# Two-layer cross-attention with top-32 selection, expert routing and self-attention

A Trainium2 kernel in raw Bass, and a series of changes to it. Each change is traced through the code, then its result is given.

The host code sorts every step of the computation into one timetable with a list per engine, and each engine walks its list in tick order. Projections of queries and keys are split by Pool into three bf16 parts, stored to DRAM as stacked rows, and loaded again by the sync queue as 48-row operands for the score matmuls. A first pass over the scores (`n0`, `c1`) gives a shift per query, which `rows_in` writes into rows 48 to 50 of the query tile, where it meets rows of ones in the key tile. The second pass (`s_0`, `s_1`, `s_z`) goes through the two `wide` PSUM buffers to the exponentials and on to the `pv` matmuls. Semaphores order the steps, most of them with values that come from the timetable, and a `Queue` object drops a wait that its engine has already passed.

## The inputs

The reference program's inputs, by name, type and shape:

~~~text
x: float32 [16, 256, 128]
ctx_1024: float32 [16, 1601, 128]
g_xattn: float32 [2]
g_ffn: float32 [2]
L0_xattn_Wq: float32 [128, 128]
L0_xattn_bq: float32 [128]
L0_xattn_Wk: float32 [128, 128]
L0_xattn_bk: float32 [128]
L0_xattn_Wv: float32 [128, 128]
L0_xattn_bv: float32 [128]
L0_xattn_Wo: float32 [128, 128]
L0_xattn_bo: float32 [128]
L0_ffn_W1: float32 [8, 128, 512]
L0_ffn_b1: float32 [8, 512]
L0_ffn_W2: float32 [8, 512, 128]
L0_ffn_b2: float32 [8, 128]
L0_ffn_Wr: float32 [128, 8]
L0_ffn_br: float32 [8]
L1_xattn_Wq: float32 [128, 128]
L1_xattn_bq: float32 [128]
L1_xattn_Wk: float32 [128, 128]
L1_xattn_bk: float32 [128]
L1_xattn_Wv: float32 [128, 128]
L1_xattn_bv: float32 [128]
L1_xattn_Wo: float32 [128, 128]
L1_xattn_bo: float32 [128]
L1_ffn_W_qkv: float32 [128, 384]
L1_ffn_b_qkv: float32 [384]
L1_ffn_W_gate: float32 [128, 8]
L1_ffn_b_gate: float32 [8]
L1_ffn_W_experts: float32 [8, 128, 128]
L1_ffn_b_experts: float32 [8, 128]
~~~

## The kernel

This version passes the check below. Parts that the changes do not touch are left out, as marked.

~~~python
import numpy as np
import concourse.bass as bass
import concourse.mybir as mybir
from concourse.alu_op_type import AluOpType as ALU
from contextlib import ExitStack
F32 = mybir.dt.float32
BF16 = mybir.dt.bfloat16
U32 = mybir.dt.uint32
I32 = mybir.dt.int32
ACT = mybir.ActivationFunctionType
AX = mybir.AxisListType
B, S, D = 16, 256, 128
NK = 1601
H, HD = 16, 8
P = 128
QT = S // P
G, HG = 4, 4
E, FF = 8, 512
PT = FF // P
TOPK = 32
NC = -(-NK // P)
KC = 24
KCUT = [round(c * NK / KC) for c in range(KC + 1)]
BANK = 512
SCALE = float(1.0 / np.sqrt(HD))
EPS = 1e-5
NEG = -3.0e38
STEEP = 2.0 ** 66
GUARD = 60.0 / SCALE
ROUND = 2.0 ** -21
KPART = (0, 0, 0, 1, 1, 2)
QPART = (0, 1, 2, 0, 1, 0)
NT = len(KPART)
ROWS = NT * HD
ROWX = ROWS + 3
NG = B * G
KB = 4
QBUF = (2, 3)
SLOT = 32
BATCH = G * SLOT
# ... lines 41 to 43 left out
def chunk(n, c):
    return min(P, n - c * P)
def flat(x):
    return x[:, :, :].rearrange("p t d -> p (t d)")
SIGNAL = dict(
# ... lines 49 to 65 left out
ORDER = dict(
# ... lines 67 to 75 left out
RANK = {e: {name: n for n, name in enumerate(names)} for e, names in ORDER.items()}
class Timetable:
    def __init__(self):
        self.steps = {e: [] for e in ORDER}
        self.small = set()
        self.value, self.rings = {}, {}
    def put(self, engine, tick, name, *key):
        self.steps[engine].append((tick, RANK[engine][name], key, name))
        return tick
    def small_tick(self, tick):
        while tick in self.small:
            tick += 1
        self.small.add(tick)
        return tick
    def settle(self):
        for engine, steps in self.steps.items():
            steps.sort(key=lambda s: (s[0], s[1], s[2]))
            total = {}
            for tick, _, key, name in steps:
                if name in SIGNAL:
                    sem, n = SIGNAL[name]
                    total[sem] = total.get(sem, 0) + n
                    assert (name, key) not in self.value, (name, key)
                    self.value[name, key] = total[sem]
    def number(self, engine, ring, names):
        taken = [(name, key) for _, _, key, name in self.steps[engine] if name in names]
        self.rings[ring] = {x: n for n, x in enumerate(taken)}
        return taken
    def after(self, name, *key):
        return self.value[name, key]
    def before(self, name, *key):
        return self.value[name, key] - SIGNAL[name][1]
    def turn(self, ring, name, *key):
        return self.rings[ring][name, key]
def timetable():
    T = Timetable()
    put = T.put
    def norm(kind, b, at):
        put("dve", at, "ln_stats", kind, b)
        put("dve", at + 1, "ln_aggr", kind, b)
        put("pool", at + 1, "ln_pow", kind, b)
        put("dve", at + 3, "ln_scale", kind, b)
        s = T.small_tick(at + 4)
        put("pe", s, "ln_turn", kind, b)
        put("act", s + 1, "ln_copy", kind, b)
        return s + 2
    def split(at, name, *key):
        put("pool", at, "split", name, *key)
        put("sp", at + 2, "split_out", name, *key)
    def rows(l, g, at):
        s = T.small_tick(at)
        put("pe", s, "row_turn", l, g)
        put("act", s + 1, "row_minus", l, g)
        put("pool", s + 2, "shift", l, g)
        put("sp", s + 3, "rows_out", l, g)
        put("sp", s + 5, "rows_in", l, g)
    def weighed(l, g, at):
        put("act", at, "att_copy", l, g)
        s = T.small_tick(at + 1)
        put("pe", s, "u_turn", l, g)
        put("dve", s + 1, "o_norm", l, g)
        return s + 2
    def project(l, b, at):
        s = T.small_tick(at)
        put("pe", s, "o_turn", l, b)
        put("act", s + 1, "o_copy", l, b)
        s = T.small_tick(s + 2)
        put("pe", s, "o_proj", l, b)
        return put("dve", s + 1, "x_add", "01"[l], b) + 1
# ... lines 145 to 172 left out
    for g in range(NG):
        b, j = divmod(g, G)
        at = SLOT * g + SCAN0
        put("sp", at - 10, "q_in", 0, g)
        for hh in range(HG):
            put("sp", at + 8 * hh - 8, "k_scan", 0, g, hh)
            for n in range(8):
                put("pe", at + 8 * hh + n, "n0", g, hh, n)
                put("dve", at + 8 * hh + n + 1, "n0_max", g, hh, n)
        put("dve", at + SLOT + 1, "n0_all", g)
        rows(0, g, at + SLOT + 2)
        at = SLOT * g + ATT0
        for c in range(NC):
            t = at + (c * 11 + 6) // NC
            if c % KB == 0:
                put("sp", t - 5, "k_att", 0, g, c // KB)
            put("pe", t, "s_0", g, c)
            put("act", t, "exp_0", g, c)
            put("pe", t + 1, "pv", 0, g, c)
        done = weighed(0, g, at + 11)
        if j < G - 1:
            continue
        at = project(0, b, done)
# ... lines 196 to 287 left out
    def __init__(self, engine):
        self.engine, self.known = engine, {}
    def wait_ge(self, sem, value):
        if self.known.get(sem.num, 0) < value:
            self.known[sem.num] = value
            self.engine.wait_ge(sem, value)
class Memory:
    pass
def build(nc, a, out):
    T = timetable()
# ... lines 298 to 301 left out
    DRAIN = dict(w_k="w_k_out", w_v="w_v_out", w_q="w_q_out", u_q="u_q_out", z_qk="z_qk_out", v_w1="v_gelu",
# ... lines 303 to 309 left out
    EXP = {"pv_z": lambda g, c: ("exp_z", (g, c)), "pv": lambda l, g, c: ("exp_%d" % l, (g, c))}
# ... lines 311 to 316 left out
    T.number("pool", "split", ("split",))
    k_atts, ctxs = (T.number("sp", n, (n,)) for n in ("k_att", "ctx_in"))
    smalls = T.number("pe", "small", ("b_o", "ln_turn", "row_turn", "u_turn", "o_turn", "o_proj", "route", "v_w2", "z_v",
                                      "flag"))
    ctx = ExitStack()
    with ctx, nc.allow_non_contiguous_dma(reason="small strided parts of weights and biases"):
        def sb(name, shape, dt=F32):
            return ctx.enter_context(nc.sbuf_tensor(name, shape, dt))
        def psum(name, n):
            return ctx.enter_context(nc.psum_tensor(name, [P, n], F32))
        def dram(name, shape, dt=F32):
            return nc.dram_tensor(name, shape, dt).ap()
# ... lines 329 to 339 left out
        b_o = [m.b_rows[64:65, l * D:(l + 1) * D] for l in range(2)]
        b_v2 = m.b_rows[64:65, 2 * D:3 * D]
        b_route = dict(v=m.b_rows[64:65, 3 * D:3 * D + E], z=m.b_rows[64:65, 3 * D + E:3 * D + 2 * E])
        w_route = dict(v=m.w_r, z=m.w_g)
        m.ctxT = sb("ctxT", [P, NK])
        m.v = [[sb(f"v{l}_{n}", [P, NC, H, HD + 1]) for n in range(2)] for l in range(2)]
        m.v2 = sb("v2", [P, QT, H, HD + 1])
        m.x = [sb(f"x{n}", [P, QT, D]) for n in range(5)]
        m.split = [(sb(f"split_f{n}", [P, BANK]), sb(f"split_b{n}", [P, 3, BANK], BF16)) for n in range(2)]
        m.q = [[sb(f"q{l}_{n}", [64, HG, S], BF16) for n in range(QBUF[l])] for l in range(2)]
        m.k_scan = [[sb(f"k_scan{l}_{n}", [ROWS, NK], BF16) for n in range(2)] for l in range(2)]
        m.k_att = [sb(f"k_att{n}", [64, HG, KB * P], BF16) for n in range(3)]
        m.kq_self = [(sb(f"k_self{n}", [64, HG, S], BF16), sb(f"q_self{n}", [64, HG, S], BF16)) for n in range(2)]
        m.s = [sb(f"s{n}", [P, NK]) for n in range(4)]
        m.cand = [sb(f"cand{n}", [P, KC, 8]) for n in range(2)]
        m.left = sb("left", [P, KC, 8])
        m.top, m.top_again = sb("top", [P, TOPK // 8 - 2, 8]), sb("top_again", [P, TOPK // 8 - 2, 8])
        m.ends = [sb(f"ends{n}", [P, HG * QT, 2, 8]) for n in range(2)]
        m.eighth, m.flag = sb("eighth", [P, 1]), [sb(f"flag{n}", [P, QT]) for n in range(2)]
        m.many, m.size, m.th = sb("many", [1, 1], I32), sb("size", [P, HG * QT]), sb("th", [P, HG * QT])
        m.part = sb("part", [P, HG * QT, 4])
        m.mx = [sb("mx0", [P, HG * QT]), m.th, sb("mx2", [P, HG * QT])]
# ... lines 362 to 379 left out
        wide = [psum(f"wide{n}", 2 * BANK) for n in range(2)]
        score = [psum(f"score{n}", BANK) for n in range(2)]
        att, small = psum("att", BANK), psum("small", BANK)
        d.k_stack = [dram(f"k_stack{l}", (B, NT, HD, H, NK), BF16) for l in range(2)]
# ... lines 384 to 386 left out
        def semaphore(name):
            return ctx.enter_context(nc.semaphore(name))
        m.sem = {name: semaphore(name) for name in sorted({s for s, _ in SIGNAL.values()})}
        sem = m.sem
        cand_done, ranked, redo = semaphore("cand_done"), semaphore("ranked"), semaphore("redo")
        consts, filled, m.set_up = semaphore("consts_done"), semaphore("ones_filled"), semaphore("zeros_set")
        sem["z_summed"] = semaphore("z_summed")
        prep_in, weights_in = semaphore("prep_weights_in"), semaphore("weights_in")
        x_in = [semaphore(f"x_in{n}") for n in range(5)]
        ctx_in, x_out = semaphore("ctx_in"), semaphore("x_out")
        split_out = [semaphore(f"split_out{n}") for n in range(2)]
        q_in = [[semaphore(f"q{l}_in{n}") for n in range(QBUF[l])] for l in range(2)]
        k_scan_in = [[semaphore(f"k_scan{l}_in{n}") for n in range(2)] for l in range(2)]
        rows_out = [semaphore(f"rows{l}_out") for l in range(3)]
        k_att_in = [semaphore(f"k_att_in{n}") for n in range(3)]
        kq_in = [semaphore(f"kq_self_in{n}") for n in range(2)]
# ... lines 403 to 425 left out
        ALL_PREP, ALL_LOADS = 16 * len(prep_loads), 16 * len(loads)
# ... lines 427 to 446 left out
        def stored(name, key):
            n = turn("split", "split", name, *key)
            return split_out[n % 2], 96 * (n // 2 + 1)
        def scan_tile(g, n):
            return HG * QT * g + n
        STAGES = dict(w=0, v=0, u=1, z=1)
        many_reg = nc.vector.alloc_register("many_reg")
        with nc.Block() as block:
            @block.tensor
            def _(tensor):
                q = Queue(tensor)
                def fill(name, *key):
                    n = turn("wide", name, *key)
                    if n >= 2:
                        q.wait_ge(sem["wide_done"], n - 1)
                    return wide[n % 2]
                def claim(name, *key):
                    n = turn("small", name, *key)
                    if n:
                        drain, of = small_drain(*smalls[n - 1])
                        if drain == "route_best":
                            q.wait_ge(sem["routed"], before(drain, *of) + 1)
                        elif drain == "check":
                            q.wait_ge(sem["checked"], before(drain, *of) + 1)
                        else:
                            q.wait_ge(sem[SIGNAL[drain][0]], after(drain, *of))
                    return small
                def turned(ps, src):
                    for t in range(QT):
                        r = tensor.transpose(ps[:, t * P:(t + 1) * P], src(t), m.ident[:, :])
                    r.then_inc(sem["small_full"], 1)
# ... lines 478 to 480 left out
                for tick, _, key, name in T.steps["pe"]:
                    if name == "b_o":
# ... lines 483 to 486 left out
                        tensor.matmul(ps[64:65, l * D:(l + 1) * D], m.b_v[:, l:l + 1], m.w_oT[:, l, :],
                                      start=True, stop=True, tile_position=(0, 64)).then_inc(sem["small_full"], 1)
                    elif name == "w_k":
                        l, b, k = key
# ... lines 491 to 493 left out
                        tensor.matmul(ps[:, 0:n], m.w_kT[:, l, :], m.ctxT[:, a0:a0 + n],
                                      start=True, stop=True).then_inc(sem["wide_full"], 1)
                    elif name == "w_v":
                        l, b, k = key
                        ps = fill(name, *key)
                        for n, c in enumerate(range(4 * k, min(4 * k + 4, NC))):
                            kc = chunk(NK, c)
                            r = tensor.matmul(ps[0:kc, n * D:(n + 1) * D], m.ctxT[:, c * P:c * P + kc], m.w_vT[:, l, :],
                                              start=True, stop=True)
                        r.then_inc(sem["wide_full"], 1)
                    elif name == "ln_turn":
# ... lines 505 to 508 left out
                    elif name in ("w_q", "u_q", "z_qk"):
# ... lines 510 to 512 left out
                        w = m.w_qkv[:, key[1], :] if kind == "z" else m.w_qT[:, STAGES[kind], :]
                        tensor.matmul(ps[:, 0:S], w, m.xnT[kind][:, :], start=True,
                                      stop=True).then_inc(sem["wide_full"], 1)
                    elif name == "n0":
                        g, hh, n = key
                        i = turn("score", name, *key)
                        if n == 0:
                            kn = HG * g + hh
                            q.wait_ge(k_scan_in[0][kn % 2], 16 * (kn // 2 + 1))
                            q.wait_ge(q_in[0][g % QBUF[0]], 32 * (g // QBUF[0]) + 16)
                        if i >= 2:
                            q.wait_ge(sem["score_max"], i - 1)
                        qt, c = divmod(n, 4)
                        a0, wd = c * BANK, min(BANK, NK - c * BANK)
                        tensor.matmul(score[i % 2][:, 0:wd], m.q[0][g % QBUF[0]][0:ROWS, hh, qt * P:(qt + 1) * P],
                                      m.k_scan[0][(HG * g + hh) % 2][:, a0:a0 + wd],
                                      start=True, stop=True).then_inc(sem["score_full"], 1)
                    elif name == "c1":
                        g, n, c = key
                        hh, qt = divmod(n, QT)
                        ps = fill(name, *key)
                        if qt == 0 and c == 0:
                            kn = HG * g + hh
                            q.wait_ge(k_scan_in[1][kn % 2], 16 * (kn // 2 + 1))
                            q.wait_ge(q_in[1][g % QBUF[1]], 32 * (g // QBUF[1]) + 16)
                        a0, wd = c * 2 * BANK, min(2 * BANK, NK - c * 2 * BANK)
                        for x in range(0, wd, BANK):
                            n0, n1 = x, min(x + BANK, wd)
                            r = tensor.matmul(ps[:, n0:n1], m.q[1][g % QBUF[1]][0:ROWS, hh, qt * P:(qt + 1) * P],
                                              m.k_scan[1][(HG * g + hh) % 2][:, a0 + n0:a0 + n1], start=True, stop=True)
                        r.then_inc(sem["wide_full"], 1)
                    elif name == "row_turn":
                        l, g = key
                        ps = claim(name, *key)
                        if l == 0:
                            q.wait_ge(sem["n0_ready"], after("n0_all", g))
                        elif l == 1:
                            q.wait_ge(sem["least_done"], after("least", g))
                        else:
                            q.wait_ge(sem["score_max"], after("z_max", g, HG - 1))
                        tensor.transpose(ps[0:8, 0:P], m.mx[l][:, :], m.ident[:, :]).then_inc(sem["small_full"], 1)
                    elif name in ("s_0", "s_1"):
                        l, (g, c) = int(name[2]), key
                        kc, kn = chunk(NK, c), turn("k_att", "k_att", l, g, c // KB)
                        rows, landed = m.q[l][g % QBUF[l]], q_in[l][g % QBUF[l]]
                        ps = fill(name, *key)
                        if c % KB == 0:
                            q.wait_ge(k_att_in[kn % 3], 16 * (kn // 3 + 1))
                        if c == 0:
                            q.wait_ge(landed, 32 * (g // QBUF[l] + 1))
                        c0 = c % KB * P
                        for j in range(HG):
                            r = tensor.matmul(ps[0:kc, j * S:(j + 1) * S], m.k_att[kn % 3][0:ROWX, j, c0:c0 + kc],
                                              rows[0:ROWX, j, :], start=(j % 2 == 0), stop=(l == 0),
                                              skip_group_check=True)
                        r.then_inc(sem["wide_full"], 1)
                    elif name == "s_z":
                        g, c = key
                        k_self, q_self = m.kq_self[g % 2]
                        ps = fill(name, *key)
                        if c == 0:
                            q.wait_ge(kq_in[g % 2], 48 * (g // 2 + 1))
                        for j in range(HG):
                            r = tensor.matmul(ps[:, j * S:(j + 1) * S], k_self[0:ROWX, j, c * P:(c + 1) * P],
                                              q_self[0:ROWX, j, :], start=(j % 2 == 0), stop=True, skip_group_check=True)
                        r.then_inc(sem["wide_full"], 1)
                    elif name == "cut_add":
                        g, c = key
                        kc, n = chunk(NK, c), turn("below", "cut", *key)
                        ps = wide[turn("wide", "s_1", *key) % 2]
                        q.wait_ge(sem["cut_done"], n + 1)
                        for x in range(0, HG * S, BANK):
                            r = tensor.matmul(ps[0:kc, x:x + BANK], m.minus_ident[0:kc, 0:kc],
                                              m.below[n % 2][0:kc, x:x + BANK], start=False, stop=True,
                                              skip_group_check=True)
                        r.then_inc(sem["cut_added"], 1)
                    elif name in ("pv", "pv_z"):
                        n = turn("pv", name, *key)
                        if name == "pv":
                            l, g, c = key
                            b, j0 = divmod(g, G)
                            kc, end, v = chunk(NK, c), c == NC - 1, m.v[l][b % 2]
                            q.wait_ge(sem["wide_done"], after("w_v_out", l, b, c // 4))
                            q.wait_ge(sem["wide_done"], after("exp_%d" % l, g, c))
                        else:
                            l, (g, c) = 2, key
                            b, j0 = divmod(g, G)
                            kc, end, v = P, c == QT - 1, m.v2
                            q.wait_ge(sem["turned"], after("z_v_out", b))
                            q.wait_ge(sem["wide_done"], after("exp_z", g, c))
# ... lines 603 to 688 left out
                    elif name == "flag":
# ... lines 690 to 692 left out
                        tensor.matmul(ps[0:1, 0:QT], m.ones_col[:, :], m.flag[(HG * g + pair) % 2][:, :],
                                      start=True, stop=True).then_inc(sem["small_full"], 1)
            @block.scalar
            def _(scalar):
                q = Queue(scalar)
                def full(name, *key):
                    n = turn("wide", name, *key)
                    q.wait_ge(sem["wide_full"], n + 1)
                    return wide[n % 2]
                def prob(name, *key):
                    n = turn("prob", name, *key)
                    if n >= 3:
                        q.wait_ge(sem["pv_done"], n - 2)
                    return m.prob[n % 3]
                for tick, _, key, name in T.steps["act"]:
# ... lines 708 to 726 left out
                    elif name == "w_v_out":
                        l, b, k = key
                        cs = range(4 * k, min(4 * k + 4, NC))
                        ps, kc = full("w_v", *key), chunk(NK, cs[-1])
                        q.wait_ge(filled, 4)
                        if b >= 2:
                            q.wait_ge(sem["pv_done"], after("pv", l, G * (b - 2) + G - 1, NC - 1))
                        scalar.activation(m.v[l][b % 2][0:kc, cs[0]:cs[-1] + 1, :, 0:HD],
                                          ps[0:kc, 0:len(cs) * D].rearrange("p (c h j) -> p c h j", h=H, j=HD),
# ... lines 736 to 750 left out
                    elif name == "z_v_out":
                        b, = key
                        q.wait_ge(sem["small_full"], after("z_v", b))
                        q.wait_ge(filled, 5)
                        if b:
                            q.wait_ge(sem["pv_done"], after("pv_z", G * b - 1, QT - 1))
# ... lines 757 to 805 left out
                    elif name in ("exp_0", "exp_1", "exp_z"):
# ... lines 807 to 810 left out
                        if name == "exp_1":
                            q.wait_ge(sem["cut_added"], after("cut_add", *key))
                        scalar.activation(pr[0:kc, :], ps[0:kc, :], ACT.Exp, scale=SCALE).then_inc(sem["wide_done"], 1)
                    elif name == "att_copy":
                        l, g = key
# ... lines 816 to 818 left out
                        else:
                            q.wait_ge(sem["pv_done"], after("pv", l, g, NC - 1))
                        if n:
                            q.wait_ge(sem["small_full"], after("u_turn", *copies[n - 1][1]))
                        scalar.activation(m.u[:, :], att[:, 0:S], ACT.Copy).then_inc(sem["att_out"], 1)
            @block.vector
            def _(vector):
# ... lines 826 to 882 left out
                for tick, _, key, name in T.steps["dve"]:
# ... lines 884 to 952 left out
                    elif name == "check":
# ... lines 954 to 961 left out
                        with vector.If(vector.snap(many_reg, min_val=0, max_val=P) > 0):
                            vector.sem_clear(redo)
                            steps = 0
                            for n in range(QT):
# ... lines 966 to 968 left out
                                for i in range(TOPK // 8):
# ... lines 970 to 975 left out
                                    vector.wait_ge(redo, steps)
                        vector.nop(nofuse=True).then_inc(sem["checked"], 1)
                    elif name == "least":
                        g, = key
# ... lines 980 to 1103 left out
                    elif name == "z_add":
# ... lines 1105 to 1111 left out
                        for e in range(E):
                            w = r.one[:, t, e:e + 1]
                            if e == 0:
                                i = vector.tensor_scalar(r.acc[:, t, :], y[:, 0:D], w, None, ALU.mult)
                            else:
                                q.wait_ge(sem["z_added"], done + e)
                                i = vector.scalar_tensor_tensor(r.acc[:, t, :], y[:, e * D:(e + 1) * D], w, r.acc[:, t, :],
                                                                ALU.mult, ALU.add)
                            i.then_inc(sem["z_added"], 1)
            @block.gpsimd
            def _(gpsimd):
                q = Queue(gpsimd)
                gpsimd.memset(m.ident[:, :], 0.0).then_inc(m.set_up, 1)
                gpsimd.memset(m.minus_ident[:, :], 0.0).then_inc(m.set_up, 1)
                gpsimd.memset(m.ones_rows[:, :], 1.0)
                gpsimd.memset(m.ones_col[:, :], 1.0)
                gpsimd.memset(m.half[:, :], -0.5).then_inc(m.set_up, 1)
                q.wait_ge(m.set_up, 3)
                gpsimd.affine_select(out=m.minus_ident[:, :], in_=m.minus_ident[:, :], compare_op=ALU.not_equal, fill=-1.0,
                                     base=0, pattern=[[-1, P]], channel_multiplier=1)
                gpsimd.affine_select(out=m.ident[:, :], in_=m.ident[:, :], compare_op=ALU.not_equal, fill=1.0,
                                     base=0, pattern=[[-1, P]], channel_multiplier=1).then_inc(consts, 1)
                for n in range(2):
                    gpsimd.memset(m.v[0][n][:, :, :, :], 1.0).then_inc(filled, 1)
                for n in range(2):
                    gpsimd.memset(m.v[1][n][:, :, :, :], 1.0).then_inc(filled, 1)
                gpsimd.memset(m.v2[:, :, :, :], 1.0).then_inc(filled, 1)
                for k_att in m.k_att:
                    gpsimd.memset(k_att[:, :, :], 1.0).then_inc(filled, 1)
                for k_self, _ in m.kq_self:
                    gpsimd.memset(k_self[:, :, :], 1.0).then_inc(filled, 1)
                for j in range(E):
                    i = gpsimd.memset(m.iota8[:, j:j + 1], float(j))
                i.then_inc(filled, 1)
                done_before = filled, 11
                for tick, _, key, name in T.steps["pool"]:
                    q.wait_ge(*done_before)
                    done_before = sem[SIGNAL[name][0]], after(name, *key)
                    if name == "ln_pow":
                        q.wait_ge(sem["normed"], after("ln_aggr", *key))
                        gpsimd.tensor_tensor(m.rstd[:, :], m.rstd[:, :], m.half[:, :],
                                             ALU.pow).then_inc(sem["pow_done"], 1)
                    elif name == "split":
                        src, of = key[0], key[1:]
                        i, done = turn("split", name, *key), before(name, *key)
                        f, part = m.split[i % 2]
                        n = min(BANK, NK - of[2] * BANK) if src == "w_k" else S
                        q.wait_ge(sem["wide_done"], after(src + "_out", *of))
                        if i >= 2:
                            q.wait_ge(split_out[i % 2], 96 * (i // 2))
                        gpsimd.tensor_copy(part[:, 0, 0:n], f[:, 0:n]).then_inc(sem["split_done"], 1)
                        q.wait_ge(sem["split_done"], done + 1)
                        gpsimd.tensor_tensor(f[:, 0:n], f[:, 0:n], part[:, 0, 0:n],
                                             ALU.subtract).then_inc(sem["split_done"], 1)
                        q.wait_ge(sem["split_done"], done + 2)
                        gpsimd.tensor_copy(part[:, 1, 0:n], f[:, 0:n]).then_inc(sem["split_done"], 1)
                        q.wait_ge(sem["split_done"], done + 3)
                        gpsimd.tensor_tensor(part[:, 2, 0:n], f[:, 0:n], part[:, 1, 0:n],
                                             ALU.subtract).then_inc(sem["split_done"], 1)
                    elif name == "shift":
                        l, g = key
                        done, minus, res, rows = before(name, *key), m.minus[l], m.res[l], m.shift[l]
                        q.wait_ge(sem["turned"], after("row_minus", *key))
                        if g:
                            q.wait_ge(rows_out[l], 16 * g)
                        gpsimd.tensor_copy(rows[:, 0, :], minus[:, :]).then_inc(sem["shift_done"], 1)
                        q.wait_ge(sem["shift_done"], done + 1)
                        gpsimd.tensor_tensor(res[:, :], minus[:, :], rows[:, 0, :],
                                             ALU.subtract).then_inc(sem["shift_done"], 1)
                        q.wait_ge(sem["shift_done"], done + 2)
                        gpsimd.tensor_copy(rows[:, 1, :], res[:, :]).then_inc(sem["shift_done"], 1)
                        q.wait_ge(sem["shift_done"], done + 3)
                        gpsimd.tensor_tensor(rows[:, 2, :], res[:, :], rows[:, 1, :],
                                             ALU.subtract).then_inc(sem["shift_done"], 1)
            @block.sync
            def _(sync):
                q = Queue(sync)
                def load_prep():
                    for dst, src in prep_loads:
                        sync.dma_start(dst, src).then_inc(prep_in, 16)
                def load_weights():
                    for dst, src in loads:
                        sync.dma_start(dst, src).then_inc(weights_in, 16)
                load_prep()
                for tick, _, key, name in T.steps["sp"]:
                    if name == "x_in":
                        b, = key
                        if b >= 5:
                            q.wait_ge(x_out, 16 * (b - 4))
                        sync.dma_start(m.x[b % 5][:, :, :],
                                       a["x"][b, :, :].rearrange("(t p) d -> p t d", p=P)).then_inc(x_in[b % 5], 16)
                    elif name == "ctx_in":
                        l, b = key
                        n = turn("ctx_in", name, *key)
                        if n:
                            q.wait_ge(sem["wide_full"], after("w_v", *ctxs[n - 1][1], 3))
                            q.wait_ge(sem["wide_full"], after("w_k", *ctxs[n - 1][1], 3))
                        sync.dma_start(m.ctxT[:, :], a["ctx_1024"][b, :, :]).then_inc(ctx_in, 16)
                        if n == 0:
                            load_weights()
                    elif name == "split_out":
# ... lines 1213 to 1215 left out
                        a0 = of[2] * BANK if src == "w_k" else 0
                        n = min(BANK, NK - a0) if src == "w_k" else S
                        if src == "w_k":
                            stack, parts = d.k_stack[of[0]][of[1]], KPART
                        elif src == "z_qk":
                            stack, parts = d.self_stack[of[1]][of[0]], (QPART, KPART)[of[1]]
                        else:
                            stack, parts = d.q_stack[STAGES[src[0]]][of[0]], QPART
                        q.wait_ge(sem["split_done"], after("split", *key))
                        for k in range(NT):
                            sync.dma_start(stack[k, :, :, a0:a0 + n].rearrange("j h s -> h j s"),
                                           part[:, parts[k], 0:n]).then_inc(split_out[i % 2], 16)
                    elif name == "q_in":
                        l, g = key
                        b, j = divmod(g, G)
                        q.wait_ge(*stored(*(("w_q", (b,)), ("u_q", (b,)))[l]))
                        if g >= QBUF[l]:
                            q.wait_ge(sem["wide_full"], after("s_%d" % l, g - QBUF[l], NC - 1))
                        sync.dma_start(m.q[l][g % QBUF[l]][0:ROWS, :, :], d.q_stack[l][b, :, :, j * HG:(j + 1) * HG, :]
                                       .rearrange("n j h s -> (n j) h s")).then_inc(q_in[l][g % QBUF[l]], 16)
                    elif name == "k_scan":
                        l, g, hh = key
                        b, kn = g // G, HG * g + hh
                        if kn % H == 0:
                            for k in range(4):
                                q.wait_ge(*stored("w_k", (l, b, k)))
                        if kn >= 2 and l == 0:
                            q.wait_ge(sem["score_full"], after("n0", (kn - 2) // HG, (kn - 2) % HG, 7))
                        elif kn >= 2:
                            q.wait_ge(sem["wide_full"], after("c1", (kn - 2) // HG, (kn - 2) % HG * QT + 1, 1))
                        sync.dma_start(m.k_scan[l][kn % 2][:, :], d.k_stack[l][b, :, :, kn % H, :]
                                       .rearrange("n j s -> (n j) s")).then_inc(k_scan_in[l][kn % 2], 16)
                    elif name == "rows_out":
                        l, g = key
                        q.wait_ge(sem["shift_done"], after("shift", *key))
                        sync.dma_start(d.rows[l][g // G, :, g % G, :, :].rearrange("k a s -> a k s"),
                                       m.shift[l][:, :, :]).then_inc(rows_out[l], 16)
                    elif name == "rows_in":
                        l, g = key
                        if l < 2:
                            dst, landed = m.q[l][g % QBUF[l]], q_in[l][g % QBUF[l]]
                        else:
                            dst, landed = m.kq_self[g % 2][1], kq_in[g % 2]
                        q.wait_ge(rows_out[l], 16 * (g + 1))
                        sync.dma_start(dst[ROWS:ROWX, :, :].rearrange("k h s -> k (h s)"),
                                       d.rows[l][g // G, :, g % G, :, :].rearrange("k a s -> k (a s)")).then_inc(landed, 16)
                    elif name == "k_att":
                        l, g, kb = key
                        b, j = divmod(g, G)
                        n = turn("k_att", name, *key)
                        a0, wd = kb * KB * P, min(KB * P, NK - kb * KB * P)
                        q.wait_ge(filled, 8)
                        for k in range(4):
                            q.wait_ge(*stored("w_k", (l, b, k)))
                        if n >= 3:
                            pl, pg, pb = k_atts[n - 3][1]
                            q.wait_ge(sem["wide_full"], after("s_%d" % pl, pg, min(KB * pb + KB, NC) - 1))
                        sync.dma_start(m.k_att[n % 3][0:ROWS, :, 0:wd], d.k_stack[l][b, :, :, j * HG:(j + 1) * HG, a0:a0 + wd]
                                       .rearrange("n j h s -> (n j) h s")).then_inc(k_att_in[n % 3], 16)
                    elif name == "kq_in":
                        g, = key
                        b, j = divmod(g, G)
                        k_self, q_self = m.kq_self[g % 2]
                        q.wait_ge(filled, 10)
                        for n in range(2):
                            q.wait_ge(*stored("z_qk", (b, n)))
                        if g >= 2:
                            q.wait_ge(sem["wide_full"], after("s_z", g - 2, QT - 1))
                        for n, dst in ((1, k_self), (0, q_self)):
                            sync.dma_start(dst[0:ROWS, :, :], d.self_stack[n][b, :, :, j * HG:(j + 1) * HG, :]
                                           .rearrange("n j h s -> (n j) h s")).then_inc(kq_in[g % 2], 16)
                    elif name == "x_out":
                        b, = key
                        q.wait_ge(sem["x_done"], after("x_add", "z", b))
                        sync.dma_start(out[b, :, :].rearrange("(t p) d -> p t d", p=P), m.x[b % 5][:, :, :]).then_inc(x_out, 16)
                q.wait_ge(x_out, 16 * B)
_OUTS = [((B, S, D), "float32")]
def kernel(**inputs):
# ... lines 1294 to 1299 left out
    for name in inputs:
# ... lines 1301 to 1307 left out
        args[name] = nc.dram_tensor(f"in_{name}_dram", v.shape, _mybir.dt.from_np(v.dtype), kind="ExternalInput").ap()
    outs = [nc.dram_tensor(f"out_{i}_dram", shape, _mybir.dt.from_np(_np.dtype(dtype)), kind="ExternalOutput").ap()
# ... lines 1310 to 1314 left out
~~~

## The check

Each version is built for the chip and then run in the instruction-level simulator with its race detector on. The run must end, and the outputs must be finite and agree with the reference within bounds. A version can fail by a data race (a PSUM bank conflict among them), a semaphore race, a deadlock, NaN or inf, wrong values, a read of memory that it has not written, or a refusal by the build. The simulator fills memory that was never written with NaN and refuses most reads of bytes that still belong to an earlier tile.

## Change 1, to the kernel above

This one passes the check and is taken as given; a later change starts from it.

~~~diff
--- before.py
+++ after.py
@@ -1243,7 +1243,7 @@
                             q.wait_ge(sem["score_full"], after("n0", (kn - 2) // HG, (kn - 2) % HG, 7))
                         elif kn >= 2:
                             q.wait_ge(sem["wide_full"], after("c1", (kn - 2) // HG, (kn - 2) % HG * QT + 1, 1))
-                        sync.dma_start(m.k_scan[l][kn % 2][:, :], d.k_stack[l][b, :, :, kn % H, :]
+                        sync.dma_start(m.k_scan[l][kn % 2][0:ROWS, :], d.k_stack[l][b, :, :, kn % H, :]
                                        .rearrange("n j s -> (n j) s")).then_inc(k_scan_in[l][kn % 2], 16)
                     elif name == "rows_out":
                         l, g = key
~~~

## Change 2, to the kernel above

~~~diff
--- before.py
+++ after.py
@@ -573,8 +573,8 @@
                         if c == 0:
                             q.wait_ge(kq_in[g % 2], 48 * (g // 2 + 1))
                         for j in range(HG):
-                            r = tensor.matmul(ps[:, j * S:(j + 1) * S], k_self[0:ROWX, j, c * P:(c + 1) * P],
-                                              q_self[0:ROWX, j, :], start=(j % 2 == 0), stop=True, skip_group_check=True)
+                            r = tensor.matmul(ps[:, j * S:(j + 1) * S], k_self[:, j, c * P:(c + 1) * P],
+                                              q_self[:, j, :], start=(j % 2 == 0), stop=True, skip_group_check=True)
                         r.then_inc(sem["wide_full"], 1)
                     elif name == "cut_add":
                         g, c = key
~~~

The `s_z` matmul contracts over every partition of `k_self` and `q_self` in place of rows `0:ROWX`. Two things are to be checked: whether rows `ROWX` to 63 of both tiles are written before `s_z` reads them, and whether the products of those rows add exactly zero to the scores.

`NT * HD` is 6 * 8, so `ROWS` is 48 and `ROWX` is 51, while `m.kq_self` gives both tiles 64 partitions. The step `kq_in` loads `dst[0:ROWS, :, :]` of each, rows 0 to 47. The step `rows_in` with l equal to 2 writes `dst[ROWS:ROWX, :, :]` of `q_self`, rows 48 to 50. The Pool loop `for k_self, _ in m.kq_self:` fills all 64 rows of `k_self` with 1.0 and passes over the second tile of the pair. Rows 51 to 63 of `k_self` are therefore written, and those of `q_self` are not.

The first `s_z` waits for `kq_in[0]` at 48, which is three DMAs of 16: the two loads and one `rows_in`. That covers rows 0 to 50. The matmul then takes `q_self[:, j, :]`, 13 rows more than were written.

Those rows meet 1.0 in `k_self`, so their products are the unwritten contents themselves and not zero. On a chip, stale bytes would enter every score. The check stops already at the read of `q_self`.

Verdict: it reads memory that it has not written, or goes out of bounds.

Result: the version read memory that it had not written, or went out of bounds.

~~~text
RuntimeError: Attempt to read data for sbuf tensor q_self0 (id: 57) accessed memory that's partially uninitialized
~~~

## Change 3, on top of change 1

~~~diff
--- before.py
+++ after.py
@@ -346,10 +346,10 @@
         m.v2 = sb("v2", [P, QT, H, HD + 1])
         m.x = [sb(f"x{n}", [P, QT, D]) for n in range(5)]
         m.split = [(sb(f"split_f{n}", [P, BANK]), sb(f"split_b{n}", [P, 3, BANK], BF16)) for n in range(2)]
-        m.q = [[sb(f"q{l}_{n}", [64, HG, S], BF16) for n in range(QBUF[l])] for l in range(2)]
-        m.k_scan = [[sb(f"k_scan{l}_{n}", [ROWS, NK], BF16) for n in range(2)] for l in range(2)]
-        m.k_att = [sb(f"k_att{n}", [64, HG, KB * P], BF16) for n in range(3)]
-        m.kq_self = [(sb(f"k_self{n}", [64, HG, S], BF16), sb(f"q_self{n}", [64, HG, S], BF16)) for n in range(2)]
+        m.q = [[sb(f"q{l}_{n}", [P, HG, S], BF16) for n in range(QBUF[l])] for l in range(2)]
+        m.k_scan = [[sb(f"k_scan{l}_{n}", [P, NK], BF16) for n in range(2)] for l in range(2)]
+        m.k_att = [sb(f"k_att{n}", [P, HG, KB * P], BF16) for n in range(3)]
+        m.kq_self = [(sb(f"k_self{n}", [P, HG, S], BF16), sb(f"q_self{n}", [P, HG, S], BF16)) for n in range(2)]
         m.s = [sb(f"s{n}", [P, NK]) for n in range(4)]
         m.cand = [sb(f"cand{n}", [P, KC, 8]) for n in range(2)]
         m.left = sb("left", [P, KC, 8])
@@ -524,7 +524,7 @@
                             q.wait_ge(sem["score_max"], i - 1)
                         qt, c = divmod(n, 4)
                         a0, wd = c * BANK, min(BANK, NK - c * BANK)
-                        tensor.matmul(score[i % 2][:, 0:wd], m.q[0][g % QBUF[0]][0:ROWS, hh, qt * P:(qt + 1) * P],
+                        tensor.matmul(score[i % 2][:, 0:wd], m.q[0][g % QBUF[0]][:, hh, qt * P:(qt + 1) * P],
                                       m.k_scan[0][(HG * g + hh) % 2][:, a0:a0 + wd],
                                       start=True, stop=True).then_inc(sem["score_full"], 1)
                     elif name == "c1":
@@ -538,7 +538,7 @@
                         a0, wd = c * 2 * BANK, min(2 * BANK, NK - c * 2 * BANK)
                         for x in range(0, wd, BANK):
                             n0, n1 = x, min(x + BANK, wd)
-                            r = tensor.matmul(ps[:, n0:n1], m.q[1][g % QBUF[1]][0:ROWS, hh, qt * P:(qt + 1) * P],
+                            r = tensor.matmul(ps[:, n0:n1], m.q[1][g % QBUF[1]][:, hh, qt * P:(qt + 1) * P],
                                               m.k_scan[1][(HG * g + hh) % 2][:, a0 + n0:a0 + n1], start=True, stop=True)
                         r.then_inc(sem["wide_full"], 1)
                     elif name == "row_turn":
@@ -562,8 +562,8 @@
                             q.wait_ge(landed, 32 * (g // QBUF[l] + 1))
                         c0 = c % KB * P
                         for j in range(HG):
-                            r = tensor.matmul(ps[0:kc, j * S:(j + 1) * S], m.k_att[kn % 3][0:ROWX, j, c0:c0 + kc],
-                                              rows[0:ROWX, j, :], start=(j % 2 == 0), stop=(l == 0),
+                            r = tensor.matmul(ps[0:kc, j * S:(j + 1) * S], m.k_att[kn % 3][:, j, c0:c0 + kc],
+                                              rows[:, j, :], start=(j % 2 == 0), stop=(l == 0),
                                               skip_group_check=True)
                         r.then_inc(sem["wide_full"], 1)
                     elif name == "s_z":
@@ -573,8 +573,8 @@
                         if c == 0:
                             q.wait_ge(kq_in[g % 2], 48 * (g // 2 + 1))
                         for j in range(HG):
-                            r = tensor.matmul(ps[:, j * S:(j + 1) * S], k_self[0:ROWX, j, c * P:(c + 1) * P],
-                                              q_self[0:ROWX, j, :], start=(j % 2 == 0), stop=True, skip_group_check=True)
+                            r = tensor.matmul(ps[:, j * S:(j + 1) * S], k_self[:, j, c * P:(c + 1) * P],
+                                              q_self[:, j, :], start=(j % 2 == 0), stop=True, skip_group_check=True)
                         r.then_inc(sem["wide_full"], 1)
                     elif name == "cut_add":
                         g, c = key
@@ -1121,6 +1121,7 @@
             @block.gpsimd
             def _(gpsimd):
                 q = Queue(gpsimd)
+                m.zeroed = 17
                 gpsimd.memset(m.ident[:, :], 0.0).then_inc(m.set_up, 1)
                 gpsimd.memset(m.minus_ident[:, :], 0.0).then_inc(m.set_up, 1)
                 gpsimd.memset(m.ones_rows[:, :], 1.0)
@@ -1136,14 +1137,22 @@
                 for n in range(2):
                     gpsimd.memset(m.v[1][n][:, :, :, :], 1.0).then_inc(filled, 1)
                 gpsimd.memset(m.v2[:, :, :, :], 1.0).then_inc(filled, 1)
-                for k_att in m.k_att:
-                    gpsimd.memset(k_att[:, :, :], 1.0).then_inc(filled, 1)
-                for k_self, _ in m.kq_self:
-                    gpsimd.memset(k_self[:, :, :], 1.0).then_inc(filled, 1)
+                for blank in (*m.q[0], *m.q[1], *(x for _, x in m.kq_self)):
+                    gpsimd.memset(blank[:, :, :], 0.0).then_inc(filled, 1)
+                for blank in (*m.k_scan[0], *m.k_scan[1]):
+                    gpsimd.memset(blank[:, :], 0.0).then_inc(filled, 1)
+                for blank in (*m.k_att, *(x for x, _ in m.kq_self)):
+                    q.wait_ge(filled, m.zeroed - 1)
+                    gpsimd.memset(blank[64:P, :, :], 0.0)
+                    gpsimd.memset(blank[32:64, :, :], 0.0).then_inc(filled, 1)
+                    q.wait_ge(filled, m.zeroed)
+                    gpsimd.memset(blank[32:ROWX, :, :], 1.0).then_inc(filled, 1)
+                    m.zeroed += 2
+                q.wait_ge(filled, 26)
                 for j in range(E):
                     i = gpsimd.memset(m.iota8[:, j:j + 1], float(j))
                 i.then_inc(filled, 1)
-                done_before = filled, 11
+                done_before = filled, 27
                 for tick, _, key, name in T.steps["pool"]:
                     q.wait_ge(*done_before)
                     done_before = sem[SIGNAL[name][0]], after(name, *key)
@@ -1228,6 +1237,7 @@
                     elif name == "q_in":
                         l, g = key
                         b, j = divmod(g, G)
+                        q.wait_ge(filled, 26)
                         q.wait_ge(*stored(*(("w_q", (b,)), ("u_q", (b,)))[l]))
                         if g >= QBUF[l]:
                             q.wait_ge(sem["wide_full"], after("s_%d" % l, g - QBUF[l], NC - 1))
~~~

The score operands grow to `P` partitions with added zero and one fills, score matmuls contract over all rows, and `filled` is recounted. Two things are to be checked: whether loads into `m.k_att` and `k_self`, still waiting for 8 and 10, follow the fills of those tiles, and whether the added rows contribute zero in `n0` and `c1` with no `rows_in` write in flight.

Before the loop over `(*m.k_att, *(x for x, _ in m.kq_self))`, `filled` rises by 5 for `m.v` and `m.v2`, 7 for `m.q` and `q_self`, and 4 for `m.k_scan`, 16 in all. The loop adds two for each of five tiles, 26, and `iota8` makes 27. The counts 8 and 10 come before those fills, yet both loads also wait on `stored` for `w_k` or `z_qk`. That needs `split_done`, which Pool raises only behind its first `q.wait_ge(*done_before)`, now `filled` at 27. Every fill precedes the loads. The added Pool waits on `filled` separate the neighbouring fills that would give one group of 16 partitions to different Q7 cores.

Rows 48 to 127 of `m.k_scan` stay 0.0, since in the version it starts from the load writes `0:ROWS`. They meet rows of `m.q` holding 0.0 or, in rows 48 to 50, an earlier group's finite shifts, so each product is zero. `rows_in` of a group follows `shift` and `row_turn`, which waits for that group's `n0_all` or `least`. The next `q_in` on the tile waits for the last `s_0` or `s_1`, which stands behind `landed` counting that `rows_in`.

Verdict: it passes the check.

Result: the version passed the check.

## Change 4, on top of change 3

~~~diff
--- before.py
+++ after.py
@@ -1142,13 +1142,11 @@
                 for blank in (*m.k_scan[0], *m.k_scan[1]):
                     gpsimd.memset(blank[:, :], 0.0).then_inc(filled, 1)
                 for blank in (*m.k_att, *(x for x, _ in m.kq_self)):
-                    q.wait_ge(filled, m.zeroed - 1)
                     gpsimd.memset(blank[64:P, :, :], 0.0)
                     gpsimd.memset(blank[32:64, :, :], 0.0).then_inc(filled, 1)
                     q.wait_ge(filled, m.zeroed)
                     gpsimd.memset(blank[32:ROWX, :, :], 1.0).then_inc(filled, 1)
                     m.zeroed += 2
-                q.wait_ge(filled, 26)
                 for j in range(E):
                     i = gpsimd.memset(m.iota8[:, j:j + 1], float(j))
                 i.then_inc(filled, 1)
@@ -1274,7 +1272,7 @@
                         b, j = divmod(g, G)
                         n = turn("k_att", name, *key)
                         a0, wd = kb * KB * P, min(KB * P, NK - kb * KB * P)
-                        q.wait_ge(filled, 8)
+                        q.wait_ge(filled, 26)
                         for k in range(4):
                             q.wait_ge(*stored("w_k", (l, b, k)))
                         if n >= 3:
@@ -1286,7 +1284,7 @@
                         g, = key
                         b, j = divmod(g, G)
                         k_self, q_self = m.kq_self[g % 2]
-                        q.wait_ge(filled, 10)
+                        q.wait_ge(filled, 26)
                         for n in range(2):
                             q.wait_ge(*stored("z_qk", (b, n)))
                         if g >= 2:
~~~

Two Pool waits on `filled` around the `m.k_att` and `k_self` fills go, and `k_att` and `kq_in` wait for 26. Two things are to be checked: whether `q.wait_ge(filled, m.zeroed)` still orders each zero fill of `blank[32:64]` before the ones over it, and whether 26 implies the last ones fill is complete with the `iota8` increment free to follow.

Sixteen increments of `filled` come before the loop, and the zero fill of `blank[32:64, :, :]` makes 17. No later increment has been issued when Pool meets `q.wait_ge(filled, m.zeroed)`, so 17 needs that fill; 19, 21, 23 and 25 work alike. The last ones fill brings 26 and `iota8` 27, and each Q7 core takes its instructions in order, so 26 does imply the ones.

The entry to the loop decides. `m.k_scan[1][1]` has `P` partitions, so its fill uses all eight Q7 cores, core 4 on partitions 64 to 79. The next instruction fills `blank[64:P, :, :]` of `m.k_att[0]`, and shares are counted from its first partition, so core 0 gets 64 to 79. The Trainium skill's "GPSIMD Engine Reference" states that consecutive Pool instructions are no barrier between cores. Pool last waited at `m.set_up`. Core 0 can write there while core 4 is still writing 1601 columns: two cores race on one group of 16 partitions. The `iota8` fills after the last ones fill repeat the fault, later in Pool's order.

Verdict: it fails with a data race.

Result: the version failed with a data race.

~~~text
RaceCondition: Serialization hazard (Pool instruction with Q7 core 4 writing SBUF partitions 64-79 then Pool instruction with Q7 core 0 writing SBUF partitions 64-79): the earlier instruction is Pool instruction #28 and engine Pool is only synchronized with Pool instructions through #9 when the current instruction issues; two Q7 cores both reading, or both writing, the same 16 SBUF partitions at the same time can corrupt data and hang the Pool engine (seen on trn2 hardware). Make the Pool engine wait for the earlier instruction's completion before it issues the current one.
Earlier instruction:
I-88195 :  PL Memset out=[dt.bfloat16@k_scan1_1_set:[[1601, 128], [1, 1601]]] mode=Const constant=0  update:S[ones_filled]++1
Current instruction:
I-88196 :  PL Memset out=[dt.bfloat16@k_att0_set+131072:[[2048, 64], [1, 2048]]] mode=Const constant=0 
~~~

## Change 5, on top of change 3

~~~diff
--- before.py
+++ after.py
@@ -1148,7 +1148,6 @@
                     q.wait_ge(filled, m.zeroed)
                     gpsimd.memset(blank[32:ROWX, :, :], 1.0).then_inc(filled, 1)
                     m.zeroed += 2
-                q.wait_ge(filled, 26)
                 for j in range(E):
                     i = gpsimd.memset(m.iota8[:, j:j + 1], float(j))
                 i.then_inc(filled, 1)
@@ -1274,7 +1273,7 @@
                         b, j = divmod(g, G)
                         n = turn("k_att", name, *key)
                         a0, wd = kb * KB * P, min(KB * P, NK - kb * KB * P)
-                        q.wait_ge(filled, 8)
+                        q.wait_ge(filled, 26)
                         for k in range(4):
                             q.wait_ge(*stored("w_k", (l, b, k)))
                         if n >= 3:
@@ -1286,7 +1285,7 @@
                         g, = key
                         b, j = divmod(g, G)
                         k_self, q_self = m.kq_self[g % 2]
-                        q.wait_ge(filled, 10)
+                        q.wait_ge(filled, 26)
                         for n in range(2):
                             q.wait_ge(*stored("z_qk", (b, n)))
                         if g >= 2:
~~~

The Pool wait for `filled` at 26 before the `iota8` fills goes, and `k_att` and `kq_in` wait for 26 in place of 8 and 10. Two things are to be checked: whether `filled` can reach 26 only once the last `blank[32:ROWX]` fill is complete, and whether every reader of `iota8` is ordered behind its fills.

The fills add 5 for `m.v` and `m.v2`, 7 for `m.q` and `q_self`, 4 for `m.k_scan` and 10 in the loop over five tiles, 26 together; `iota8` adds the 27th. Each Q7 core takes its instructions in order and an instruction completes once all eight cores are done, so the `iota8` increment cannot stand in for the last ones fill. The signal after the `iota8` fills also keeps its place and value, with `done_before = filled, 27`.

What decides lies between two neighbouring Pool instructions. The last pass of the loop fills `blank[32:ROWX, :, :]` of a `k_self`, 19 partitions from 32, and shares are counted from the first of them, so core 0 writes partitions 32 to 47. The first fill of `m.iota8[:, j:j + 1]` runs over all partitions, which gives 32 to 47 to core 2. The Trainium skill's "GPSIMD Engine Reference" says that consecutive Pool instructions are no barrier between cores and asks for a wait on the earlier one's completion. No wait is left here. Core 2, idle in the ones fill, can start while core 0 is still writing: two cores race on the same 16 partitions.

Verdict: it fails with a data race.

Result: the version failed with a data race.

~~~text
RaceCondition: Serialization hazard (Pool instruction with Q7 core 0 writing SBUF partitions 32-47 then Pool instruction with Q7 core 2 writing SBUF partitions 32-47): the earlier instruction is Pool instruction #43 and engine Pool is only synchronized with Pool instructions through #42 when the current instruction issues; two Q7 cores both reading, or both writing, the same 16 SBUF partitions at the same time can corrupt data and hang the Pool engine (seen on trn2 hardware). Make the Pool engine wait for the earlier instruction's completion before it issues the current one.
Earlier instruction:
I-88220 :  PL Memset wait:S[ones_filled]>=25 out=[dt.bfloat16@k_self1_set+32768:[[1024, 19], [1, 1024]]] mode=Const constant=16256  update:S[ones_filled]++1
Current instruction:
[cut]
~~~
